# A change to a kernel

A Trainium2 kernel in raw Bass. Each change is traced through the code before it is run; then its result is given, and at the end why.

## The reference

~~~python
import numpy as np
import jax
import jax.numpy as jnp
def _softmax(x, axis=-1):
    return jax.nn.softmax(x, axis=axis)
def _gelu(x):
    return jax.nn.gelu(x, approximate=True)
def _silu(x):
    return jax.nn.silu(x)
def _sigmoid(x):
    return jax.nn.sigmoid(x)
def _layernorm(x, axis=-1, eps=1e-05):
    m = jnp.mean(x, axis=axis, keepdims=True)
    v = jnp.var(x, axis=axis, keepdims=True)
    return (x - m) / jnp.sqrt(v + eps)
def _scatter_add(tgt, idx, src, axis=0):
    return tgt.at[idx].add(src)
def _segment_sum(src, seg, n):
    return jax.ops.segment_sum(src, seg, n)
kernel_name = 'mk_rec_standalone_d1_rec_r8_3430cf'
def setup_inputs(seed: int=0):
    np.random.seed(seed)
    _w = jnp.asarray
    def _rec_inputs():
        import jax
        import jax.numpy as jnp
        _rk = jax.random.key(seed)
        r_state = -0.000928989 + 1.00043 * jax.random.normal(jax.random.fold_in(_rk, 1), (1024, 256), jnp.float32)
        r_token = jax.random.randint(jax.random.fold_in(_rk, 2), (1024,), 49, 31986, jnp.int32)
        return (r_state, r_token)
    r_state, r_token = _rec_inputs()
    def _L0_rec_setup():
        import jax, jax.numpy as jnp
        import numpy as np
        VOCAB = 4000
        HIDDEN = 256
        NLAYERS = 6
        BATCH = 512
        key = jax.random.key(seed)
        k1, k2, k3, k4 = jax.random.split(key, 4)
        state = jax.random.normal(k1, (BATCH, HIDDEN), dtype=jnp.float32)
        token = jax.random.randint(k2, (BATCH,), 0, VOCAB, dtype=jnp.int32)
        ih = jax.random.normal(k3, (NLAYERS, VOCAB, HIDDEN), dtype=jnp.float32) * 0.02
        hh = jax.random.normal(k4, (NLAYERS, HIDDEN, HIDDEN), dtype=jnp.float32) * 0.02
        return {'state': state, 'token': token, 'ih': ih, 'hh': hh}
    _L0_rec_all = _L0_rec_setup()
    _L0_rec_in = {k: v for k, v in _L0_rec_all.items() if k in ('ih', 'hh')}
    del _L0_rec_all
    return {'r_state': r_state, 'r_token': r_token, 'L0_rec_ih': _L0_rec_in['ih'], 'L0_rec_hh': _L0_rec_in['hh']}
def reference(r_state, r_token, L0_rec_ih, L0_rec_hh):
    import jax
    import jax.numpy as jnp
    def _L0_rec_ref(state, token, ih, hh):
        import jax, jax.numpy as jnp
        import numpy as np
        VOCAB = 4000
        HIDDEN = 256
        NLAYERS = 6
        BATCH = 512
        n_layers = ih.shape[0]
        for i in range(n_layers):
            gate = ih[i][token]
            state = jnp.tanh(state + jnp.matmul(state, hh[i]) * gate)
        return state
    y = _L0_rec_ref(r_state, r_token, L0_rec_ih, L0_rec_hh)
    return y
_drawn_inputs = setup_inputs
def setup_inputs(seed=0):
    import zlib
    import numpy as np
    out = dict(_drawn_inputs(seed))
    spreads = {}
    factors = {'L0_rec_ih': 3.854, 'L0_rec_hh': 3.835}
    for name, (base, spread) in spreads.items():
        noise = np.random.default_rng([zlib.crc32(name.encode()), seed]).standard_normal(out[name].shape)
        drawn = base * np.exp(spread * noise) if base else spread * noise
        out[name] = jnp.asarray(drawn.astype(out[name].dtype))
    for name, factor in factors.items():
        out[name] = (out[name] * factor).astype(out[name].dtype)
    return out
~~~

## The kernel

This version passes the check below. Lines that stand in the diff are not repeated here, as marked.

~~~python
import concourse.bass as bass
from concourse import mybir
from contextlib import ExitStack
P = 128
BATCH = 1024
HIDDEN = 256
LAYERS = 6
VOCAB = 4000
KC = HIDDEN // P
QUARTERS = 4
QB = BATCH // QUARTERS
TILES = BATCH // P
TPQ = TILES // QUARTERS
PART_LAYERS = [6]
PARTS = len(PART_LAYERS)
FIRST_LAYER = [sum(PART_LAYERS[:h]) for h in range(PARTS)]
# ... lines 17 to 41 stand in the diff
    w_v = hh.rearrange("l (c p) n -> l p c n", p=P)
    with ExitStack() as ctx:
        def sb(name, shape, dt):
            return ctx.enter_context(nc.sbuf_tensor(name, shape, dt))
        def sem(name):
            return ctx.enter_context(nc.semaphore(name))
        def quarter_sems(name):
            return [sem(f"{name}{q}") for q in range(QUARTERS)]
        def unit_sems(name):
            return [sem(f"{name}{u}") for u in range(UNITS)]
        tok = sb("tok", [P, TILES], i32)
# ... lines 53 to 59 stand in the diff
        w = sb("w", [P, LAYERS, KC, HIDDEN], f32)
        wr = sb("wr", [P, LAYERS, KC, 2, HIDDEN], f32r)
        s = sb("s", [P, KC, BATCH], f32)
        sh = sb("sh", [P, 2, KC, BATCH], f32r)
        sl = sb("sl", [P, 2, KC, BATCH], f32r)
        pre = sb("pre", [P, KC, BATCH], f32)
        gate_t = sb("gate_t", [P, 2, UNITS, HB], f32)
        gp = sb("gp", [P, QUARTERS, TPQ, HIDDEN], f32)
        ident = sb("ident", [P, P], f32)
        prod_bank = [ctx.enter_context(nc.psum_tensor(f"prod{u}", [P, HB], f32)) for u in range(UNITS)]
        turned_bank = [ctx.enter_context(nc.psum_tensor(f"turned{u}", [P, HB], f32)) for u in range(UNITS)]
        prod = [bank.rearrange("p (t n) -> p t n", t=TPQ) for bank in prod_bank]
        turned = [bank.rearrange("p (c b) -> p c b", c=KC) for bank in turned_bank]
        spread = [bank[:, :] for bank in turned_bank[1:1 + PIECES]]
        end_bank = [prod_bank[UNITS - 1][:, 0:QB], prod_bank[0][:, 0:QB]]
        gated_end = gp[:, 0].rearrange("p t n -> p (t n)")
        tok_in = sem("tok_in")
        row_in = sem("row_in")
        spread_ready = sem("spread_ready")
        state_in = quarter_sems("state_in")
        w_in = [sem(f"w_in{l}") for l in range(LAYERS)]
        gate_in = [sem(f"gate_in{t}") for t in range(TILES)]
        ident_zero = sem("ident_zero")
# ... lines 83 to 90 stand in the diff
        wh_ready = sem("wh_ready")
        wl_ready = sem("wl_ready")
        prod_ready = quarter_sems("prod_ready")
        gated = quarter_sems("gated")
        turn_ready = quarter_sems("turn_ready")
        pre_ready = quarter_sems("pre_ready")
        sh_ready = quarter_sems("sh_ready")
        s_ready = quarter_sems("s_ready")
        sl_ready = quarter_sems("sl_ready")
        gates_turned = unit_sems("gates_turned")
        gates_copied = unit_sems("gates_copied")
        unit_prod = unit_sems("unit_prod")
        unit_gated = unit_sems("unit_gated")
        unit_pre = unit_sems("unit_pre")
        unit_sh = unit_sems("unit_sh")
        unit_s = unit_sems("unit_s")
        unit_sl = unit_sems("unit_sl")
        end_prod = sem("end_prod")
        end_gated = sem("end_gated")
        end_pre = sem("end_pre")
        end_s = sem("end_s")
        out_done = sem("out_done")
        def done(n):
            return n // QUARTERS + 1
        def wide_done(l):
            return l - WIDE + 1
        def of_quarter(x, q):
            return x[:, :, q * QB:(q + 1) * QB]
        def of_unit(x, h, c):
            return x[:, c, h * HB:(h + 1) * HB]
        def end_half(x, i):
# ... lines 122 to 130 stand in the diff
            return spread[i].unsqueeze(1).to_broadcast([P, count, PIECE * HIDDEN])
        with nc.Block() as block:
            @block.sync
            def _(sp):
                def load_state(q):
                    sp.dma_start(of_quarter(s, q), state_v[q]).then_inc(state_in[q], 16)
                def load_weights(l):
                    sp.dma_start(w[:, l], w_v[l]).then_inc(w_in[l], 16)
                sp.dma_start(tok[:, :], token).then_inc(tok_in, 16)
                load_state(0)
                load_state(1)
                sp.wait_ge(state_in[0], 16)
                load_state(2)
                sp.wait_ge(w_in[0], 16)
                load_state(3)
                sp.wait_ge(state_in[1], 16)
                load_weights(1)
                sp.wait_ge(state_in[2], 16)
                load_weights(2)
                sp.wait_ge(state_in[3], 16)
                load_weights(3)
                for l in range(4, LAYERS):
                    sp.wait_ge(w_in[l - 3], 16)
                    load_weights(l)
                def store(u, columns):
                    h, c = divmod(u, KC)
                    sp.dma_start(out_v[h, c, :, columns], of_unit(s, h, c)[:, columns]).then_inc(out_done, 16)
                for u in [0, 1]:
                    sp.wait_ge(unit_s[u], wide_done(LAYERS - 1))
                    store(u, slice(0, HB))
                sp.wait_ge(unit_s[UNITS - 1], wide_done(LAYERS - 1))
                store(UNITS - 1, slice(0, QB))
                sp.wait_ge(unit_s[UNITS - 2], wide_done(LAYERS - 1))
                store(UNITS - 2, slice(0, HB))
                sp.wait_ge(end_s, 1)
                store(UNITS - 1, slice(QB, HB))
                sp.wait_ge(out_done, 16 * (UNITS + 1))
# ... lines 168 to 194 stand in the diff
                        bounds_check=last_fetched, oob_is_err=False,
                    ).then_inc(gate_in[t], 16)
                def low_state(q):
                    l = WIDE - 1
                    pool.wait_ge(s_ready[q], WIDE)
                    nc.gpsimd.tensor_tensor(of_quarter(sl[:, l % 2], q), of_quarter(s, q),
                                            of_quarter(sh[:, l % 2], q).bitcast(f32), ALU.subtract).then_inc(sl_ready[q], 1)
                def wide_low_state(l, h, c):
                    u = h * KC + c
                    pool.wait_ge(unit_s[u], wide_done(l))
# ... lines 205 to 231 stand in the diff
            @block.scalar
            def _(act):
                act.dma_start(last_row[:, :, :], last_row_v).then_inc(row_in, 16)
                act.dma_start(w[:, 0], w_v[0]).then_inc(w_in[0], 16)
                def fill(i, t, count):
                    act.wait_ge(spread_ready, i + 1)
                    nc.scalar.copy(filled(i, t, count), filling(i, count)).then_inc(filled_act, 1)
# ... lines 239 to 249 stand in the diff
                    act.wait_ge(gates_turned[u], wide_done(l))
                    if l > WIDE + 1:
                        act.wait_ge(unit_gated[u], wide_done(l - 2))
                    nc.scalar.copy(gate_t[:, l % 2, u], turned_bank[u][:, :]).then_inc(gates_copied[u], 1)
                def wide_tanh(l, h, c):
                    u = h * KC + c
                    act.wait_ge(unit_pre[u], wide_done(l))
# ... lines 257 to 282 stand in the diff
                    copy_gates(l + 1, 0, 0)
                    copy_gates(l + 1, 0, 1)
                    wide_tanh(l, 1, 1)
                    copy_gates(l + 1, 1, 0)
                    copy_gates(l + 1, 1, 1)
                wide_tanh(LAYERS - 1, 0, 0)
                wide_tanh(LAYERS - 1, 0, 1)
                act.wait_ge(unit_pre[UNITS - 1], wide_done(LAYERS - 1))
                nc.scalar.activation(end_half(s, 0), end_half(pre, 0), ACT.Tanh).then_inc(unit_s[UNITS - 1], 1)
                wide_tanh(LAYERS - 1, 1, 0)
                act.wait_ge(end_pre, 1)
# ... lines 294 to 323 stand in the diff
                def gating(n):
                    q = n % QUARTERS
                    dve.wait_ge(prod_ready[q], done(n))
                    for t in range(q * TPQ, (q + 1) * TPQ):
                        if t in EARLY_TILES:
                            dve.wait_ge(patched, t + 1)
                        else:
                            dve.wait_ge(gate_in[t], 16)
                    nc.vector.tensor_tensor(gp[:, q], prod[q][:, :, :], gates_of(n, 0, TPQ), ALU.mult).then_inc(gated[q], 1)
                def sum_up(n):
# ... lines 334 to 339 stand in the diff
                    dve.wait_ge(gates_copied[u], wide_done(l))
                    nc.vector.tensor_tensor(prod_bank[u][:, :], prod_bank[u][:, :], gate_t[:, l % 2, u], ALU.mult).then_inc(unit_gated[u], 1)
                def wide_sum(l, h, c):
# ... lines 343 to 373 stand in the diff
                            for c in range(KC):
                                wide_gating(l, h, c)
                                wide_sum(l, h, c)
                l, u = LAYERS - 1, UNITS - 2
                dve.wait_ge(unit_prod[u], wide_done(l))
                dve.wait_ge(gates_copied[u], wide_done(l))
                nc.vector.tensor_tensor(gated_end, prod_bank[u][:, :], gate_t[:, l % 2, u], ALU.mult).then_inc(unit_gated[u], 1)
                u = UNITS - 1
                dve.wait_ge(gates_copied[u], wide_done(l))
                dve.wait_ge(unit_prod[u], wide_done(l))
                nc.vector.tensor_tensor(end_bank[0], end_bank[0], gate_t[:, l % 2, u, 0:QB], ALU.mult).then_inc(unit_gated[u], 1)
                dve.wait_ge(unit_gated[u], wide_done(l))
                nc.vector.tensor_tensor(end_half(pre, 0), end_bank[0], end_half(s, 0), ALU.add).then_inc(unit_pre[u], 1)
                dve.wait_ge(end_prod, 1)
                nc.vector.tensor_tensor(end_bank[1], end_bank[1], gate_t[:, l % 2, u, QB:HB], ALU.mult).then_inc(end_gated, 1)
                dve.wait_ge(end_gated, 1)
                nc.vector.tensor_tensor(end_half(pre, 1), end_bank[1], end_half(s, 1), ALU.add).then_inc(end_pre, 1)
            @block.tensor
            def _(pe):
                def plain(n):
                    l, q = divmod(n, QUARTERS)
                    pe.wait_ge(w_in[l], 16)
                    if l == 0:
                        pe.wait_ge(state_in[q], 16)
                    else:
                        pe.wait_ge(s_ready[q], l)
                    for t in range(TPQ):
                        for c in range(KC):
                            last = nc.tensor.matmul(prod[q][:, t, :], of_quarter(s, q)[:, c, t * P:(t + 1) * P], w[:, l, c, :],
                                                    start=c == 0, stop=c == KC - 1)
                    last.then_inc(prod_ready[q], 1)
                def turn(n):
                    q = n % QUARTERS
                    pe.wait_ge(gated[q], done(n))
                    for t in range(TPQ):
                        for c in range(KC):
                            last = nc.tensor.transpose(turned[q][:, c, t * P:(t + 1) * P],
                                                       gp[:, q, t, c * P:(c + 1) * P], ident[:, :])
# ... lines 412 to 424 stand in the diff
                        pe.wait_ge(gates_copied[u], wide_done(l - 1))
                    for t in range(TPH):
                        column = l * HIDDEN + c * P
                        last = nc.tensor.transpose(turned_bank[u][:, t * P:(t + 1) * P],
# ... lines 429 to 448 stand in the diff
                    for k in range(KC):
                        if l > WIDE:
                            pe.wait_ge(unit_sl[h * KC + k], wide_done(l - 1))
                        last = nc.tensor.matmul(bank, wr[:, l, k, 0, c * P:(c + 1) * P],
# ... lines 453 to 458 stand in the diff
                pe.wait_ge(row_in, 16)
                for i in range(PIECES):
                    columns = spread[i].rearrange("p (l m c) -> p l c m", l=PIECE, m=P)
                    for l in range(PIECE):
                        for c in range(KC):
                            last = nc.tensor.transpose(columns[:, l, c], last_row[:, i * PIECE + l, c:c + 1].to_broadcast([P, P]),
                                                       ident[:, :])
# ... lines 466 to 498 stand in the diff
                    for h in range(HALVES):
                        for c in range(KC):
                            wide_product(l, h, c)
                l = LAYERS - 1
                for h in range(HALVES):
                    for c in range(KC):
                        turn_gates(l, h, c)
# ... lines 506 to 514 stand in the diff
    from concourse import mybir as _mybir
    from concourse.bass_utils import run_bass_kernel_spmd as _run
    ih = _np.asarray(L0_rec_ih).transpose(1, 0, 2)
    arrays = {
        "state_t": _np.ascontiguousarray(_np.asarray(r_state).T),
        "token": _np.ascontiguousarray(_np.asarray(r_token).reshape(TILES, P).T),
        "hh": _np.ascontiguousarray(_np.asarray(L0_rec_hh)),
    }
    for h, l in enumerate(FIRST_LAYER):
        arrays[f"gates{h}"] = _np.ascontiguousarray(ih[:, l:l + PART_LAYERS[h]]).reshape(VOCAB, -1)
    nc = _bacc.Bacc("TRN2", target_bir_lowering=False, num_devices=1)
    dram = {n: nc.dram_tensor(f"{n}_dram", a.shape, _mybir.dt.from_np(a.dtype), kind="ExternalInput").ap() for n, a in arrays.items()}
    out_t = nc.dram_tensor("out_t_dram", (HIDDEN, BATCH), _mybir.dt.float32, kind="ExternalOutput").ap()
    recurrent_cells(nc, dram["state_t"], dram["token"], [dram[f"gates{h}"] for h in range(PARTS)], dram["hh"], out_t)
    r = _run(nc, [{f"{n}_dram": a for n, a in arrays.items()}], core_ids=[0])
    return _np.ascontiguousarray(r.results[0]["out_t_dram"].T)
~~~

## The check

Each version is built for the chip and then run in the instruction-level simulator with its race detector on. The run must end, and the outputs must be finite and agree with the reference within bounds. A version can fail by a data race, a semaphore race, a deadlock, NaN or inf, wrong values, a read of memory that it has not written, or a refusal by the build. The simulator fills memory that was never written with NaN and refuses most reads of bytes that still belong to an earlier tile.

## Change 1, to the kernel above

~~~diff
--- before.py
+++ after.py
@@ -17,25 +17,21 @@
 HALVES = 2
 HB = BATCH // HALVES
 TPH = TILES // HALVES
-WIDE = 2
+WIDE = 1
 STEPS = WIDE * QUARTERS
 UNITS = HALVES * KC
 WARM_UP = 6
-EARLY_TILES = [0, 1, 2]
+EARLY_TILES = [0, 1]
 PIECE = 2
 PIECES = LAYERS // PIECE
-HALF = LAYERS // 2 * HIDDEN
-EARLY, REST = slice(0, HALF), slice(HALF, 2 * HALF)
-DVE_FILLS = [(0, 3, 1), (0, 4, 2), (0, 6, 2)]
-ACT_FILLS = [(1, 3, 1), (2, 3, 1), (1, 4, 2), (2, 4, 2), (1, 6, 2), (2, 6, 2), (2, 0, 3)]
-REST_BEHIND = 5
-ROUND_BEHIND = {1: 2, 2: 3, 3: 4}
+DVE_FILLS = [(0, 2, 1), (0, 3, 1), (0, 4, 2), (0, 6, 2)]
+ACT_FILLS = [(1, 2, 1), (2, 2, 1), (1, 3, 1), (2, 3, 1), (1, 4, 2), (2, 4, 2), (1, 6, 2), (2, 6, 2)]
+DVE_LOW = [0, 1]
 def recurrent_cells(nc, state_t, token, gate_rows, hh, out_t):
     f32, f32r = mybir.dt.float32, mybir.dt.float32r
     i32, u32 = mybir.dt.int32, mybir.dt.uint32
     ALU, ACT = mybir.AluOpType, mybir.ActivationFunctionType
     table = gate_rows[0]
-    half_table = table.rearrange("v (h n) -> (v h) n", n=HALF)
     last_row_v = table[VOCAB - 1, :].rearrange("(l p c) -> p l c", l=LAYERS, p=P)
     state_v = state_t.rearrange("(c p) (q b) -> q p c b", p=P, q=QUARTERS)
     out_v = out_t.rearrange("(c p) (h b) -> h c p b", p=P, h=HALVES)
@@ -53,7 +49,6 @@
         tok_held = sb("tok_held", [P, TILES], f32)
         wrap = sb("wrap", [P, TILES], f32)
         row_of = sb("row_of", [P, TILES], i32)
-        half_of = sb("half_of", [P, TILES], i32)
         is_last = sb("is_last", [P, len(EARLY_TILES)], i32)
         last_row = sb("last_row", [P, LAYERS, KC], f32)
         gate = sb("gate", [P, TILES, LAYERS * HIDDEN], f32)
@@ -83,8 +78,6 @@
         ident_ready = sem("ident_ready")
         index_step = sem("index_step")
         rows_ready = sem("rows_ready")
-        halves_ready = sem("halves_ready")
-        early_in = [sem(f"early_in{t}") for t in EARLY_TILES]
         patched = sem("patched")
         filled_dve = sem("filled_dve")
         filled_act = sem("filled_act")
@@ -122,9 +115,6 @@
             return of_unit(x, HALVES - 1, KC - 1)[:, i * QB:(i + 1) * QB]
         def fills_of(t, fills):
             return max(i + 1 for i, (_, first, count) in enumerate(fills) if first <= t < first + count)
-        def act_fills_of(t):
-            count = fills_of(t, ACT_FILLS)
-            return count + 1 if count > REST_BEHIND else count
         def filled(i, t, count):
             return gate[:, t:t + count, i * PIECE * HIDDEN:(i + 1) * PIECE * HIDDEN]
         def filling(i, count):
@@ -168,27 +158,13 @@
             @block.gpsimd
             def _(pool):
                 last_fetched = nc.gpsimd.to_reg(VOCAB - 2)
-                last_half_fetched = nc.gpsimd.to_reg(2 * (VOCAB - 2))
-                nc.gpsimd.memset(ident[:, :], 0.0).then_inc(ident_zero, 1)
                 pool.wait_ge(ident_zero, 1)
                 nc.gpsimd.affine_select(out=ident[:, :], in_=ident[:, :], compare_op=ALU.not_equal, fill=1.0,
                                         base=0, pattern=[[-1, P]], channel_multiplier=1).then_inc(ident_ready, 1)
-                def gather_early(t):
-                    nc.gpsimd.indirect_dma_start(
-                        gate[:, t, EARLY], None, half_table,
-                        bass.IndirectOffsetOnAxis(half_of[:, t:t + 1].bitcast(u32), 0),
-                        bounds_check=last_half_fetched, oob_is_err=False,
-                    ).then_inc(early_in[t], 16)
-                def gather_rest(t):
-                    pool.wait_ge(filled_act, act_fills_of(t))
-                    nc.gpsimd.indirect_dma_start(
-                        gate[:, t, REST], None, half_table,
-                        bass.IndirectOffsetOnAxis(half_of[:, t:t + 1].bitcast(u32), 0),
-                        element_offset=HALF, bounds_check=last_half_fetched, oob_is_err=False,
-                    ).then_inc(gate_in[t], 16)
                 def gather(t):
-                    pool.wait_ge(filled_dve, fills_of(t, DVE_FILLS))
-                    pool.wait_ge(filled_act, act_fills_of(t))
+                    if t not in EARLY_TILES:
+                        pool.wait_ge(filled_dve, fills_of(t, DVE_FILLS))
+                        pool.wait_ge(filled_act, fills_of(t, ACT_FILLS))
                     nc.gpsimd.indirect_dma_start(
                         gate[:, t], None, table,
                         bass.IndirectOffsetOnAxis(row_of[:, t:t + 1].bitcast(u32), 0),
@@ -205,27 +181,22 @@
                     nc.gpsimd.tensor_tensor(of_unit(sl[:, l % 2], h, c), of_unit(s, h, c),
                                             of_unit(sh[:, l % 2], h, c).bitcast(f32), ALU.subtract).then_inc(unit_sl[u], 1)
                 def low_weights(l):
-                    pool.wait_ge(wh_ready, l - 1)
+                    pool.wait_ge(wh_ready, wide_done(l))
                     nc.gpsimd.tensor_tensor(wr[:, l, :, 1], w[:, l], wr[:, l, :, 0].bitcast(f32), ALU.subtract).then_inc(wl_ready, 1)
-                pool.wait_ge(halves_ready, 1)
-                for t in EARLY_TILES:
-                    gather_early(t)
                 pool.wait_ge(rows_ready, 1)
-                for t in range(len(EARLY_TILES), TILES):
+                for t in range(TILES):
                     gather(t)
-                for t in EARLY_TILES:
-                    gather_rest(t)
-                for l in range(WIDE, LAYERS - 1):
+                for l in range(WIDE, WIDE + 3):
                     low_weights(l)
-                low_state(0)
-                low_state(1)
-                low_weights(LAYERS - 1)
-                low_state(2)
-                low_state(3)
+                for q in range(QUARTERS):
+                    if q not in DVE_LOW:
+                        low_state(q)
                 for l in range(WIDE, LAYERS - 1):
                     for h in range(HALVES):
                         for c in range(KC):
                             wide_low_state(l, h, c)
+                    if WIDE + 3 <= l + 2 < LAYERS:
+                        low_weights(l + 2)
                 u = UNITS - 2
                 pool.wait_ge(unit_gated[u], wide_done(LAYERS - 1))
                 nc.gpsimd.tensor_tensor(of_unit(pre, 1, 0), gated_end, of_unit(s, 1, 0), ALU.add).then_inc(unit_pre[u], 1)
@@ -239,11 +210,11 @@
                 def round_weights(l):
                     act.wait_ge(w_in[l], 16)
                     nc.scalar.copy(wr[:, l, :, 0], w[:, l]).then_inc(wh_ready, 1)
-                def tanh(n):
-                    l, q = divmod(n, QUARTERS)
-                    act.wait_ge(pre_ready[q], done(n))
-                    if l == WIDE - 1:
-                        nc.scalar.activation(of_quarter(sh[:, l % 2], q), of_quarter(pre, q), ACT.Tanh).then_inc(sh_ready[q], 1)
+                def tanh_rounded(q):
+                    act.wait_ge(pre_ready[q], WIDE)
+                    nc.scalar.activation(of_quarter(sh[:, (WIDE - 1) % 2], q), of_quarter(pre, q), ACT.Tanh).then_inc(sh_ready[q], 1)
+                def tanh(q):
+                    act.wait_ge(pre_ready[q], WIDE)
                     nc.scalar.activation(of_quarter(s, q), of_quarter(pre, q), ACT.Tanh).then_inc(s_ready[q], 1)
                 def copy_gates(l, h, c):
                     u = h * KC + c
@@ -257,26 +228,34 @@
                     if l < LAYERS - 1:
                         nc.scalar.activation(of_unit(sh[:, l % 2], h, c), of_unit(pre, h, c), ACT.Tanh).then_inc(unit_sh[u], 1)
                     nc.scalar.activation(of_unit(s, h, c), of_unit(pre, h, c), ACT.Tanh).then_inc(unit_s[u], 1)
-                early = slice(0, len(EARLY_TILES))
-                for i, t, count in ACT_FILLS[:REST_BEHIND]:
+                for i, t, count in ACT_FILLS:
                     fill(i, t, count)
-                nc.scalar.copy(gate[:, early, HALF:HALF + HIDDEN],
-                               spread[1][:, HIDDEN:2 * HIDDEN].unsqueeze(1).to_broadcast([P, len(EARLY_TILES), HIDDEN]),
-                               ).then_inc(filled_act, 1)
-                for i, t, count in ACT_FILLS[REST_BEHIND:]:
-                    fill(i, t, count)
-                for n in range(STEPS - 2):
-                    tanh(n)
-                    if n in ROUND_BEHIND:
-                        round_weights(ROUND_BEHIND[n])
-                copy_gates(WIDE, 0, 0)
-                copy_gates(WIDE, 0, 1)
-                round_weights(LAYERS - 1)
-                tanh(STEPS - 2)
-                tanh(STEPS - 1)
-                copy_gates(WIDE, 1, 0)
-                copy_gates(WIDE, 1, 1)
-                for l in range(WIDE, LAYERS - 1):
+                tanh_rounded(0)
+                tanh(0)
+                round_weights(1)
+                copy_gates(1, 0, 0)
+                tanh_rounded(1)
+                tanh(1)
+                round_weights(2)
+                round_weights(3)
+                tanh_rounded(2)
+                copy_gates(1, 0, 1)
+                tanh(2)
+                copy_gates(1, 1, 0)
+                tanh_rounded(3)
+                tanh(3)
+                copy_gates(1, 1, 1)
+                wide_tanh(1, 0, 0)
+                wide_tanh(1, 0, 1)
+                copy_gates(2, 0, 0)
+                copy_gates(2, 0, 1)
+                wide_tanh(1, 1, 0)
+                wide_tanh(1, 1, 1)
+                copy_gates(2, 1, 0)
+                copy_gates(2, 1, 1)
+                round_weights(4)
+                round_weights(5)
+                for l in range(2, LAYERS - 1):
                     wide_tanh(l, 0, 0)
                     wide_tanh(l, 0, 1)
                     wide_tanh(l, 1, 0)
@@ -294,30 +273,26 @@
                 nc.scalar.activation(end_half(s, 1), end_half(pre, 1), ACT.Tanh).then_inc(end_s, 1)
             @block.vector
             def _(dve):
+                nc.vector.memset(ident[:, :], 0.0).then_inc(ident_zero, 1)
                 dve.wait_ge(tok_in, 16)
                 nc.vector.tensor_scalar(tok_held[:, :], tok[:, :], -float(VOCAB), float(VOCAB - 1), ALU.max, ALU.min).then_inc(index_step, 1)
                 dve.wait_ge(index_step, 1)
-                nc.vector.tensor_scalar(wrap[:, :], tok_held[:, :], 0.0, 2.0 * VOCAB, ALU.is_lt, ALU.mult).then_inc(index_step, 1)
+                nc.vector.tensor_scalar(wrap[:, :], tok_held[:, :], 0.0, float(VOCAB), ALU.is_lt, ALU.mult).then_inc(index_step, 1)
                 dve.wait_ge(index_step, 2)
-                nc.vector.scalar_tensor_tensor(half_of[:, :], tok_held[:, :], 2.0, wrap[:, :], ALU.mult, ALU.add).then_inc(halves_ready, 1)
-                dve.wait_ge(halves_ready, 1)
-                nc.vector.tensor_scalar(row_of[:, :], half_of[:, :], 0.5, None, ALU.mult).then_inc(rows_ready, 1)
+                nc.vector.tensor_tensor(row_of[:, :], tok_held[:, :], wrap[:, :], ALU.add).then_inc(rows_ready, 1)
                 dve.wait_ge(rows_ready, 1)
                 nc.vector.tensor_scalar(is_last[:, :], row_of[:, 0:len(EARLY_TILES)], VOCAB - 1.5, None, ALU.is_gt).then_inc(index_step, 1)
                 def fill(i, t, count):
                     dve.wait_ge(spread_ready, i + 1)
                     nc.vector.tensor_copy(filled(i, t, count), filling(i, count)).then_inc(filled_dve, 1)
-                def patch(t):
-                    dve.wait_ge(early_in[t], 16)
-                    nc.vector.copy_predicated(gate[:, t, 0:PIECE * HIDDEN], is_last[:, t:t + 1].to_broadcast([P, PIECE * HIDDEN]),
-                                              spread[0]).then_inc(patched, 1)
-                def patch_rest():
-                    dve.wait_ge(filled_act, REST_BEHIND + 1)
-                    early = slice(0, len(EARLY_TILES))
-                    nc.vector.copy_predicated(gate[:, early, PIECE * HIDDEN:HALF],
-                                              is_last[:, :].unsqueeze(2).to_broadcast([P, len(EARLY_TILES), HIDDEN]),
-                                              spread[1][:, 0:HIDDEN].unsqueeze(1).to_broadcast([P, len(EARLY_TILES), HIDDEN]),
-                                              ).then_inc(patched, 1)
+                def patch(i, t, count):
+                    for early in range(t, t + count):
+                        dve.wait_ge(gate_in[early], 16)
+                    if i > 0:
+                        dve.wait_ge(filled_act, len(ACT_FILLS) - PIECES + 1 + i)
+                    nc.vector.copy_predicated(filled(i, t, count),
+                                              is_last[:, t:t + count].unsqueeze(2).to_broadcast([P, count, PIECE * HIDDEN]),
+                                              filling(i, count)).then_inc(patched, 1)
                 def gates_of(n, first, count):
                     l, q = divmod(n, QUARTERS)
                     return gate[:, q * TPQ + first:q * TPQ + first + count, l * HIDDEN:(l + 1) * HIDDEN]
@@ -334,6 +309,10 @@
                     q = n % QUARTERS
                     dve.wait_ge(turn_ready[q], done(n))
                     nc.vector.tensor_tensor(of_quarter(pre, q), turned[q][:, :, :], of_quarter(s, q), ALU.add).then_inc(pre_ready[q], 1)
+                def low_state(q):
+                    dve.wait_ge(s_ready[q], WIDE)
+                    nc.vector.tensor_tensor(of_quarter(sl[:, (WIDE - 1) % 2], q), of_quarter(s, q),
+                                            of_quarter(sh[:, (WIDE - 1) % 2], q).bitcast(f32), ALU.subtract).then_inc(sl_ready[q], 1)
                 def wide_gating(l, h, c):
                     u = h * KC + c
                     dve.wait_ge(unit_prod[u], wide_done(l))
@@ -343,31 +322,25 @@
                     u = h * KC + c
                     dve.wait_ge(unit_gated[u], wide_done(l))
                     nc.vector.tensor_tensor(of_unit(pre, h, c), prod_bank[u][:, :], of_unit(s, h, c), ALU.add).then_inc(unit_pre[u], 1)
-                for i, t, count in DVE_FILLS[:2]:
+                for i, t, count in DVE_FILLS[:3]:
                     fill(i, t, count)
                 dve.wait_ge(index_step, 3)
-                patch(0)
-                for i, t, count in DVE_FILLS[2:]:
+                patch(0, 0, 1)
+                for i, t, count in DVE_FILLS[3:]:
                     fill(i, t, count)
-                patch(1)
+                patch(0, 1, 1)
                 gating(0)
-                patch(2)
                 sum_up(0)
                 gating(1)
-                patch_rest()
+                patch(1, 0, len(EARLY_TILES))
                 sum_up(1)
+                patch(2, 0, len(EARLY_TILES))
                 gating(2)
+                low_state(0)
                 sum_up(2)
-                gating(4)
+                low_state(1)
                 gating(3)
                 sum_up(3)
-                sum_up(4)
-                gating(5)
-                sum_up(5)
-                gating(6)
-                gating(7)
-                sum_up(6)
-                sum_up(7)
                 for l in range(WIDE, LAYERS):
                     for h in range(HALVES):
                         if (l, h) != (LAYERS - 1, HALVES - 1):
@@ -412,13 +385,12 @@
                     last.then_inc(turn_ready[q], 1)
                 def turn_gates(l, h, c):
                     u = h * KC + c
-                    pe.wait_ge(gated[2 * h], 1)
-                    pe.wait_ge(gated[2 * h + 1], 1)
-                    if h == 0 and l < LAYERS // 2:
-                        pe.wait_ge(patched, len(EARLY_TILES) + 1)
-                    elif h == 0:
-                        for t in EARLY_TILES:
-                            pe.wait_ge(gate_in[t], 16)
+                    if l == WIDE:
+                        for t in range(h * TPH, (h + 1) * TPH):
+                            if t not in EARLY_TILES:
+                                pe.wait_ge(gate_in[t], 16)
+                    if h == 0:
+                        pe.wait_ge(patched, len(EARLY_TILES) + l // PIECE)
                     if l == WIDE:
                         pe.wait_ge(pre_ready[u], WIDE)
                     else:
@@ -429,20 +401,31 @@
                                                    gate[:, h * TPH + t, column:column + P], ident[:, :])
                     last.then_inc(gates_turned[u], 1)
                 def wide_product(l, h, c):
-                    u = h * KC + c
-                    product(l, h, c, prod_bank[u][:, :], slice(0, HB), unit_prod[u])
-                def product(l, h, c, bank, tokens, ready):
-                    pe.wait_ge(wl_ready, l - 1)
+                    high_product(l, h, c)
+                    low_product(l, h, c)
+                def high_product(l, h, c):
+                    u = h * KC + c
+                    rounded(l, h, c, prod_bank[u][:, :], slice(0, HB))
+                    low_of_weights(l, h, c, prod_bank[u][:, :], slice(0, HB))
+                def low_product(l, h, c):
+                    u = h * KC + c
+                    low_of_state(l, h, c, prod_bank[u][:, :], slice(0, HB), unit_prod[u])
+                def rounded(l, h, c, bank, tokens):
                     for k in range(KC):
                         if l == WIDE:
                             pe.wait_ge(sh_ready[2 * h + k], 1)
                         else:
                             pe.wait_ge(unit_sh[h * KC + k], wide_done(l - 1))
-                    for half in range(2):
-                        for k in range(KC):
-                            nc.tensor.matmul(bank, wr[:, l, k, half, c * P:(c + 1) * P],
-                                             of_unit(sh[:, (l - 1) % 2], h, k)[:, tokens],
-                                             start=half == 0 and k == 0, stop=False, skip_group_check=True)
+                    pe.wait_ge(wh_ready, wide_done(l))
+                    for k in range(KC):
+                        nc.tensor.matmul(bank, wr[:, l, k, 0, c * P:(c + 1) * P], of_unit(sh[:, (l - 1) % 2], h, k)[:, tokens],
+                                         start=k == 0, stop=False, skip_group_check=True)
+                def low_of_weights(l, h, c, bank, tokens):
+                    pe.wait_ge(wl_ready, wide_done(l))
+                    for k in range(KC):
+                        nc.tensor.matmul(bank, wr[:, l, k, 1, c * P:(c + 1) * P], of_unit(sh[:, (l - 1) % 2], h, k)[:, tokens],
+                                         start=False, stop=False, skip_group_check=True)
+                def low_of_state(l, h, c, bank, tokens, ready):
                     if l == WIDE:
                         pe.wait_ge(sl_ready[2 * h], 1)
                         pe.wait_ge(sl_ready[2 * h + 1], 1)
@@ -453,6 +436,12 @@
                                                 of_unit(sl[:, (l - 1) % 2], h, k)[:, tokens],
                                                 start=False, stop=k == KC - 1, skip_group_check=True)
                     last.then_inc(ready, 1)
+                def end_product(i, ready):
+                    l, h, c = LAYERS - 1, HALVES - 1, KC - 1
+                    tokens = slice(i * QB, (i + 1) * QB)
+                    rounded(l, h, c, end_bank[i], tokens)
+                    low_of_weights(l, h, c, end_bank[i], tokens)
+                    low_of_state(l, h, c, end_bank[i], tokens, ready)
                 pe.wait_ge(ident_ready, 1)
                 for _ in range(WARM_UP):
                     nc.tensor.transpose(turned[0][:, 0, 0:P], ident[:, :], ident[:, :])
@@ -466,33 +455,43 @@
                     last.then_inc(spread_ready, 1)
                 plain(0)
                 plain(1)
+                turn(0)
                 plain(2)
-                turn(0)
-                plain(3)
+                turn_gates(1, 0, 0)
                 pe.wait_ge(filled_dve, len(DVE_FILLS))
                 pe.wait_ge(patched, len(EARLY_TILES))
                 turn(1)
-                plain(4)
+                plain(3)
+                turn_gates(1, 0, 1)
+                turn_gates(2, 0, 0)
+                pe.wait_ge(filled_act, len(ACT_FILLS) - 1)
                 pe.wait_ge(patched, len(EARLY_TILES) + 1)
                 turn(2)
-                plain(5)
-                pe.wait_ge(filled_act, len(ACT_FILLS) + 1)
+                rounded(1, 0, 0, prod_bank[0][:, :], slice(0, HB))
+                rounded(1, 0, 1, prod_bank[1][:, :], slice(0, HB))
+                low_of_weights(1, 0, 0, prod_bank[0][:, :], slice(0, HB))
+                low_of_weights(1, 0, 1, prod_bank[1][:, :], slice(0, HB))
+                turn_gates(1, 1, 0)
+                pe.wait_ge(filled_act, len(ACT_FILLS))
+                pe.wait_ge(patched, len(EARLY_TILES) + 2)
                 turn(3)
-                turn(4)
-                plain(6)
-                turn(5)
-                turn_gates(WIDE, 0, 0)
-                plain(7)
-                turn_gates(WIDE, 0, 1)
-                turn(6)
-                turn(7)
-                wide_product(WIDE, 0, 0)
-                wide_product(WIDE, 0, 1)
-                turn_gates(WIDE, 1, 0)
-                turn_gates(WIDE, 1, 1)
-                wide_product(WIDE, 1, 0)
-                wide_product(WIDE, 1, 1)
-                for l in range(WIDE + 1, LAYERS - 1):
+                low_product(1, 0, 0)
+                low_product(1, 0, 1)
+                turn_gates(1, 1, 1)
+                turn_gates(2, 0, 1)
+                high_product(1, 1, 0)
+                high_product(1, 1, 1)
+                low_product(1, 1, 0)
+                low_product(1, 1, 1)
+                turn_gates(2, 1, 0)
+                turn_gates(2, 1, 1)
+                wide_product(2, 0, 0)
+                wide_product(2, 0, 1)
+                high_product(2, 1, 0)
+                high_product(2, 1, 1)
+                low_product(2, 1, 0)
+                low_product(2, 1, 1)
+                for l in range(3, LAYERS - 1):
                     for h in range(HALVES):
                         for c in range(KC):
                             turn_gates(l, h, c)
@@ -506,9 +505,9 @@
                 wide_product(l, 0, 0)
                 wide_product(l, 0, 1)
                 wide_product(l, 1, 0)
-                product(l, 1, 1, end_bank[0], slice(0, QB), unit_prod[UNITS - 1])
+                end_product(0, unit_prod[UNITS - 1])
                 pe.wait_ge(unit_pre[0], wide_done(l))
-                product(l, 1, 1, end_bank[1], slice(QB, HB), end_prod)
+                end_product(1, end_prod)
 def kernel(r_state, r_token, L0_rec_ih, L0_rec_hh):
     import numpy as _np
     import concourse.bacc as _bacc
~~~

### Trace

1. The hunks, in order.
- Constants: `WIDE` = 1, `EARLY_TILES` = [0, 1], new `DVE_FILLS` (4 entries), `ACT_FILLS` (8 entries), `DVE_LOW`. `half_table`, `half_of`, `halves_ready`, `early_in` and `act_fills_of` go.
- Pool: the `ident` memset moves to DVE. All eight tiles use whole-row `gather`, early ones without fill waits. `low_weights` waits `wh_ready >= wide_done(l)`. Low states 0 and 1 move to DVE.
- ACT: `tanh` splits in two; new hand order with `copy_gates` and `round_weights`.
- DVE: `row_of` computed directly; general `patch(i, t, count)` on `gate`, reading `spread[i]`; new `low_state`; new order.
- PE: new waits in `turn_gates`; `product` splits into `rounded`, `low_of_weights`, `low_of_state`; new order on `turned_bank` and `prod_bank`.

2. Constants. `wide_done(l)` = l − 1 + 1 = l. KC = 2, TPQ = 2, TPH = 4, PIECES = 3, UNITS = 4. `spread[i]` is `turned_bank[1 + i]`. `turn_gates(l, h, c)` writes `turned_bank[2h + c]`; `turn(q)` writes `turned_bank[q]`.

3. The order on each engine.
- PE: spread, plain0, plain1, turn0, plain2, tg(1,0,0), turn1, plain3, tg(1,0,1), tg(2,0,0), turn2, rounded and low_of_weights of units 0 and 1, tg(1,1,0), turn3, low products, and so on.
- DVE: three fills, patch(0,0,1), fill, patch(0,1,1), gating0, sum0, gating1, patch(1), sum1, patch(2), gating2, low0, sum2, low1, gating3, sum3.
- ACT: 8 fills, tr0, t0, rw1, cg(1,0,0), tr1, t1, rw2, rw3, tr2, cg(1,0,1), t2, cg(1,1,0), tr3, t3, cg(1,1,1), wide tanh (1,0,0), (1,0,1), cg(2,0,0), and on.

4. Can the waits all be met?
- Fills need only `spread_ready`. Gathers 0 and 1 need only `rows_ready`. Gathers 2 to 7 need fills; for t = 7 `fills_of` gives `filled_dve >= 4`, which comes after patch(0,0,1), itself needing only `gate_in[0]`.
- turn0 needs gating0, which needs `patched >= 2` and plain0. tg(1,0,0) needs `gate_in[2]`, `gate_in[3]`, `patched >= 2 + 1//2 = 2` and `pre_ready[0]` from sum0. All are reachable.
- turn1 needs gating1, which needs plain1. tg(1,0,1) needs sum1, which follows patch(1) with `filled_act >= 8 − 3 + 1 + 1 = 7`. Reachable.
- tg(2,0,0) needs `patched >= 3` and `gates_copied[0] >= 1`. On ACT cg(1,0,0) follows t0 and rw1 and needs only tg(1,0,0). Reachable.
- turn2 needs gating2, after patch(2) with `filled_act >= 8`. `rounded(1,0,·)` needs tr0, tr1 and `wh_ready >= 1`. `low_of_weights` needs `wl_ready >= 1` from Pool after the gathers. Pool's `low_weights(1..3)` need rw1 to rw3, which need only t1 and the weight loads.
- tg(1,1,0) needs sum2, after low0 (t0). turn3 needs gating3, after low1 (t1). `low_product(1,0,·)` needs `sl_ready[0]` and `sl_ready[1]`. tg(2,0,1) needs cg(1,0,1), which follows tr2 (sum2). Low products (1,1,·) need Pool's low_state 2 and 3, which need t2 and t3.
- Later: Pool issues `low_weights(4)` after layer 2's low states and `low_weights(5)` after layer 3's; rw4 and rw5 are issued before the ACT loop. PE needs `wl_ready >= 4` at layer 4. No cycle appears.

5. The spread banks: are all readers complete before the overwrite?
- Bank 1: readers are 4 DVE fills and patches 1 and 2. turn1 is behind `filled_dve >= 4` and `patched >= 2`. Closed.
- Bank 2: ACT fills 1, 3, 5, 7 and patch 3. turn2 is behind `filled_act >= 7` and `patched >= 3`. Closed.
- Bank 3: ACT fill 8 last and patch 4. turn3 is behind `filled_act >= 8` and `patched >= 4`. Closed.
- The Trainium skill, PSUM — Partial Sum Buffer, says two engines reading one bank at once also collide. patch(1) waits `filled_act >= 7` and patch(2) `>= 8`, the last ACT read of each bank, so they stay apart.

6. Gate transposes and copies.
- tg(1,0,0) overwrites bank 0 after sum0 through `pre_ready[0]`; tg(2,0,0) follows cg(1,0,0) through `gates_copied[0]`.
- cg(2,0,0) waits `gates_turned[0] >= 2` and, as 2 > WIDE + 1 is false, no `unit_gated`. It writes `gate_t[:, 0]` for the first time; layer 1 uses slot 1.
- Layer 1 columns lie in piece 0, patched at count 2. Layer 2 lies in piece 1, count 3. Layer 4 needs count 4. These match.
- With the `gated` waits removed, tg(1,1,0) takes `gate_in[4..7]` directly; the fills precede those gathers.

7. The early tiles are now never filled. The gather skips rows above `last_fetched` = 3998, so those partitions stay unwritten until `copy_predicated` supplies the last row where `row_of > 3998.5`. The skip condition and the predicate coincide. Three patches cover all 1536 columns of tiles 0 and 1, each after `gate_in`. `is_last` is covered by `index_step >= 3` before the first patch.

8. Does layer 1 overwrite `prod_bank` while layer 0 reads it? `rounded(1,0,0)` waits `sh_ready[0]`, which implies sum0, turn0 and gating0 completed; bank 1 likewise through `sh_ready[1]`. `high_product(1,1,·)` waits `sh_ready[2]` and `sh_ready[3]`. The interleaved groups use different banks, each opening with `start=k == 0`. For layer 2, `unit_sh` implies `wide_sum` completed.

9. `low_state(q)` reads `sh` while waiting only on `s_ready[q]`. The write of `sh` is tr(q), issued before t(q) on ACT. The same PSUM page states that the ScalarE queue is strict FIFO. The removed `tanh` had this pair adjacent; now cg(1,0,1) sits between tr2 and t2, with the order tr, then t, kept. The increment is attached to t(q), the later instruction.

10. Overwrites of `s`, `pre`, `sh`, `sl`.
- t(q) overwrites `s` after sum_up(q) and plain(q) through `pre_ready[q]`.
- Wide tanh (1,0,c) overwrites `s`, read by DVE's low0 and low1; it needs `unit_pre`, which descends from the low product that waited on `sl_ready[0..1]`. Half 1 is the same through `sl_ready[2..3]`.
- `wide_sum(1,0,c)` overwrites `pre`, read by t0 and t1; `sl_ready` implies `s_ready`. Closed.
- `wide_sum(1,·)` reads `s` through the same chain.
- Layer 0 writes slot 0 of `sh` and `sl`, and layer 1 reads `(l − 1) % 2` = 0. Layer 2's tanh rewrites slot 0: `unit_pre` of layer 2 descends from PE products issued after layer 1's, and the Trainium skill, TensorE: Matmul & The Clock Gate, says matmuls complete in program order.

11. Legality and counts.
- DVE's `low_state` has two SBUF inputs starting at partition 0 and writes float32r; whether VectorE may write float32r the Trainium skill does not say.
- `row_of` is a float add into int32, exact below 2^24. `copy_predicated` takes one PSUM input.
- `wh_ready` now counts from layer 1, so count l means layer l. `rounded` waits on it directly.
- The `ident` memset is ordered by `ident_zero`.

12. Weighing. No wait cycle and no unordered bank use follows from the printed lines. The riskiest access is turn2 overwriting `spread[1]`, closed by `filled_act >= len(ACT_FILLS) - 1` and `patched >= len(EARLY_TILES) + 1`. Residual risks are the float32r write on DVE and the implied `sh` order. The forecast is a pass.

Verdict before the run: it passes the check (chance of passing: 72 in 100).

### Result

The version passed the check.

## Why change 1 passed

A near version failed with a data race:

~~~text
PsumBankConflict: PSUM bank conflict (core 0): DVE READ(turned2) and the earlier Activation READ(turned2) both use PSUM bank 6, partitions 0-31, and nothing orders them: the earlier instruction is Activation instruction #9 and engine DVE is only synchronized with Activation instructions through #0.
Prior Instruction I-174 : ACT TensorCopy wait:S[spread_ready]>=2 out=[dt.float32@gate_set+9728:[[12288, 128], [1536, 2], [1, 512]]] in=[dt.float32@turned2_set:[[512, 128], [0, 2], [1, 512]]]  update:S[filled_act]++1
[cut]
~~~

From that version to this one:

~~~diff
--- before.py
+++ after.py
@@ -289,4 +289,6 @@
                     for early in range(t, t + count):
                         dve.wait_ge(gate_in[early], 16)
+                    if i > 0:
+                        dve.wait_ge(filled_act, len(ACT_FILLS) - PIECES + 1 + i)
                     nc.vector.copy_predicated(filled(i, t, count),
                                               is_last[:, t:t + count].unsqueeze(2).to_broadcast([P, count, PIECE * HIDDEN]),
@@ -329,9 +331,9 @@
                 patch(0, 1, 1)
                 gating(0)
-                patch(1, 0, len(EARLY_TILES))
                 sum_up(0)
                 gating(1)
+                patch(1, 0, len(EARLY_TILES))
+                sum_up(1)
                 patch(2, 0, len(EARLY_TILES))
-                sum_up(1)
                 gating(2)
                 low_state(0)
~~~

The weakest place is the new `patch(i, t, count)`. It makes VectorE read `spread[1]` and `spread[2]`, the banks that ScalarE's fills also read. The deciding rule is in the Trainium skill, PSUM — Partial Sum Buffer: two engines on one bank and quadrant at once collide, a read against a read included. The message applies the same rule.

The line that keeps it right is `dve.wait_ge(filled_act, len(ACT_FILLS) - PIECES + 1 + i)`. For i = 1 it gives 8 − 3 + 1 + 1 = 7, and the seventh fill, `(1, 6, 2)`, is ScalarE's last fill from `spread[1]`. For i = 2 it gives 8, the fill `(2, 6, 2)`. For i = 0 only VectorE reads `spread[0]`.

The near version lacks this wait. Its message names I-174, a ScalarE copy from `turned2` to `gate` offset 9728 = 6 × 1536 + 512, which is the fill `(1, 6, 2)`. The VectorE instruction is not printed. VectorE reads `turned2` in two places, and `sum_up(2)` stands behind `turn(2)`, which waits for the seventh fill through `pe.wait_ge(filled_act, len(ACT_FILLS) - 1)`. That leaves the `copy_predicated` of `patch(1, 0, len(EARLY_TILES))`, whose only own waits were `gate_in[0]` and `gate_in[1]`, and those gathers no longer wait on any fill. A conflict of `patch(2, ...)` on `turned3` would follow the same way (not run).

On a chip. No chip run of this version is shown, and a pass in the simulator leaves that open.

The trace in hindsight. The forecast was right. Step 5 decided it: it cited the read-against-read collision and matched counts 7 and 8 to ScalarE's last fills. Step 12 named `turn(2)` as riskiest, while the near version failed at `patch(1, ...)`.

Step 7, "Three patches cover all 1536 columns": there are four calls, over three pieces. Step 4, "itself needing only `gate_in[0]`": `dve.wait_ge(index_step, 3)` also precedes it.

Step 7 assumed that rows above `bounds_check` are skipped. Step 9 took completion order from queue order. The result settles, for the build and simulator only, that VectorE's float32r write to `sl` and the read of `sh` behind `s_ready[q]` are accepted.

To carry over. When a change gives a PSUM bank a new reader on VectorE while ScalarE also reads it, find the count of ScalarE's last read of that bank ahead of the new reader and check that the new reader waits for it, itself or through another engine. Two reads need this order as much as a read and a write.
